# A change to a kernel

A Trainium2 kernel in raw Bass. Each change is traced through the code before it is run; then its result is given, and at the end why.

## The inputs

From the reference program:

~~~python
kernel_name = 'mk_decoder_postln_d1_seqx_r8_25c900'
~~~

The reference program's inputs, by name, type and shape:

~~~text
x: float32 [8, 256, 256]
ctx_512: float32 [8, 64, 64]
L0_attn_Wq: float32 [256, 256]
L0_attn_bq: float32 [256]
L0_attn_Wk: float32 [256, 256]
L0_attn_bk: float32 [256]
L0_attn_Wv: float32 [256, 256]
L0_attn_bv: float32 [256]
L0_attn_Wo: float32 [256, 256]
L0_attn_bo: float32 [256]
L0_attn_latent_keys: float32 [64, 256]
L0_xattn_Wq: float32 [2048, 256]
L0_xattn_w_kc_q: float32 [16, 128, 192]
L0_xattn_w_kc_kv: float32 [16, 128, 64]
L0_xattn_W_qr: float32 [16, 192, 64]
L0_xattn_W_kr: float32 [16, 64, 64]
L0_xattn_Wo: float32 [256, 2048]
L0_ffn_w1: float32 [1024, 256]
L0_ffn_g1: float32 [256]
L0_ffn_w2: float32 [1024, 256]
L0_ffn_g2: float32 [256]
L0_ffn_w3: float32 [256, 1024]
L0_ffn_g3: float32 [1024]
~~~

## The kernel

This version passes the check below. Parts that the changes do not touch are left out, as marked.

~~~python
from contextlib import ExitStack
import numpy as np
import concourse.bass as bass
from concourse import mybir
ALU = mybir.AluOpType
ACT = mybir.ActivationFunctionType
AX = mybir.AxisListType.X
F32 = mybir.dt.float32
BF16 = mybir.dt.bfloat16
P = 128
D = 256
KD = D // P
BATCH, SEQ = 8, 256
TILES = BATCH * SEQ // P
H = 16
HD = D // H
L = 64
WIDE = H * L
PAIRS = H // 2
TOPK = 4
DC, RR, DCQ, HK = 64, 64, 192, 128
FF = 1024
FC = FF // P
LN_EPS, RMS_EPS, QUANT_MIN = 1e-5, 1e-8, 1e-4
ROUND = 12582912.0
QMAX = 127.0
HALF_ATANH = 0.5493061443340549
SLOTS = TILES + 5
LOOP_FROM, LOOP_TO = 3, 7
def decoder_layer(nc, a, out):
    with ExitStack() as ctx:
        def sb(name, shape, dt=F32):
            return ctx.enter_context(nc.sbuf_tensor(name, shape, dt))
        def sems(*names):
            return [ctx.enter_context(nc.semaphore(n)) for n in names]
        x_sb = sb("x_sb", [P, TILES, D])
        xT = sb("xT", [P, BATCH, KD, SEQ])
        wqT1 = sb("wqT1", [P, KD, D])
        wvT1 = sb("wvT1", [P, KD, D])
        woT1 = sb("woT1", [P, KD, D])
        bqv = sb("bqv", [P, 2, KD])
        bo_row = sb("bo_row", [P, D])
        lat_k = sb("lat_k", [P, KD, 4 * L])
        lat_v = sb("lat_v", [P, PAIRS, 2 * HD])
        ident = sb("ident", [P, P])
        ones = sb("ones", [P, P])
        minus_half = sb("minus_half", [P, 4])
        kv_bd = sb("kv_bd", [P, BATCH, P])
        ctx_raw = sb("ctx_raw", [P, 2, BATCH * L])
        rope_sb = sb("rope_sb", [P, 2, L])
        kv_cur = sb("kv_cur", [P, P])
        A_sb = sb("A_sb", [P, PAIRS, D])
        C_sb = sb("C_sb", [P, PAIRS, D])
        wkrT = sb("wkrT", [RR, H, DC])
        wkckv = sb("wkckv", [P, H, DC])
        T2 = sb("T2", [P, H * DC])
        tern12 = sb("tern12", [P, 2, KD, FF], BF16)
        tern3 = sb("tern3", [P, FC, D], BF16)
        g12 = sb("g12", [P, 2, D])
        g3 = sb("g3", [P, FF])
        region_q = sb("region_q", [P, H * D])
        wqx = region_q[:, :].rearrange("p (h d) -> p h d", h=H)
        region_c = sb("region_c", [P, 2 * H * HK])
        wkcqT_a = region_c[:, 0:H * HK].rearrange("p (h k) -> p h k", h=H)
        wkcqT_b = region_c[0:DCQ - P, H * HK:2 * H * HK].rearrange("p (h k) -> p h k", h=H)
        region_o = sb("region_o", [P, H * D])
        woTx = region_o[:, :].rearrange("p (h d) -> p h d", h=H)
        w12_raw = region_o[:, :].rearrange("p (w k f) -> p w k f", w=2, k=KD)
        th = region_o[:, 0:FF]
        hh = region_o[:, FF:2 * FF]
        hg = region_o[:, 2 * FF:3 * FF]
        junk_h = region_o[:, 3 * FF:4 * FF]
        region_r = sb("region_r", [P, H * DCQ])
        wqrT = region_r[0:RR, :].rearrange("p (h q) -> p h q", h=H)
        P2_even_odd = [region_r[:, 0:WIDE], region_r[:, 2 * WIDE:3 * WIDE]]
        PT2 = region_r[:, WIDE:2 * WIDE].rearrange("p (c t) -> p c t", c=PAIRS)
        region_t = sb("region_t", [P, 2 * WIDE])
        T1a, T1b = region_t[:, 0:WIDE], region_t[0:DCQ - P, WIDE:2 * WIDE]
        B_sb = region_t[:, :].rearrange("p (k n) -> p k n", k=KD)
        V_sb = sb("V_sb", [P, PAIRS, D])
        w3_raw = V_sb
        QT = sb("QT", [P, KD, SEQ])
        Ls = sb("Ls", [P, WIDE])
        mask = sb("mask", [P, WIDE])
        m8 = sb("m8", [P, H, 8])
        d4 = sb("d4", [P, H, TOPK])
        r1 = sb("r1", [P, 2, H])
        PT1 = sb("PT1", [P, PAIRS, P])
        AT = sb("AT", [P, KD, P])
        xb = sb("xb", [P, D])
        y = [sb(f"y{k}", [P, D]) for k in (1, 2, 3)]
        x1 = [sb(f"x1_{k}", [P, D]) for k in range(2)]
        x2 = [sb(f"x2_{k}", [P, D]) for k in range(2)]
        x3 = [sb(f"x3_{k}", [P, D]) for k in range(2)]
        x1T = sb("x1T", [P, KD, P])
        m2 = sb("m2", [P, H])
        r2 = sb("r2", [P, 2, H])
        stats = sb("stats", [P, 3, 6])
        moments = sb("moments", [P, 3, 2])
        spread = sb("spread", [P, 4])
        rstd = sb("rstd", [P, 4])
        xg = sb("xg", [P, 2, D])
        junk_x = sb("junk_x", [P, D])
        sqx = sb("sqx", [P, 4])
        amax = sb("amax", [P, 2])
        cq = sb("cq", [P, 2])
        icq = sb("icq", [P, 2])
        sq = sb("sq", [P, 2])
        dq = sb("dq", [P, 2])
        tq = sb("tq", [P, 2, 2])
        xqT = sb("xqT", [P, 2 * KD, P], BF16)
        sqh = sb("sqh", [P, 1])
        ch = sb("ch", [P, 4])
        dq3 = sb("dq3", [P, 2])
        hqT = sb("hqT", [P, FC, P], BF16)
        atanh_q = sb("atanh_q", [P, 3])
        prep = sb("prep", [P, 10, 3])
        wide = [ctx.enter_context(nc.psum_tensor(f"wide{k}", [P, WIDE], F32)) for k in range(3)]
        small = [ctx.enter_context(nc.psum_tensor(f"small{k}", [P, 512], F32)) for k in range(2)]
        ld_s1, ld_x, ld_ctx, ld_a, ld_c, ld_g, ld_raw, stored = sems(
            "ld_s1", "ld_x", "ld_ctx", "ld_a", "ld_c", "ld_g", "ld_raw", "stored")
        ld_xT = sems(*[f"ld_xT{b}" for b in range(BATCH)])
        c_zero, c_ident, c_const, c_kv, c_chain, c_tern, c_mean = sems(
            "c_zero", "c_ident", "c_const", "c_kv", "c_chain", "c_tern", "c_mean")
        pre_mm, pre_ev, pre_abs, pre_sum, pre_ln, pre_lnin = sems(
            "pre_mm", "pre_ev", "pre_abs", "pre_sum", "pre_ln", "pre_lnin")
        (p_QT, p_x1T, p_xqT, p_L1, p_L2, p_z1, p_z2, p_e0, p_e1, p_PT1, p_WT, p_hT, p_O1, p_PT2,
         p_O2, p_O3) = sems(*("p_QT p_x1T p_xqT p_L1 p_L2 p_z1 p_z2 p_e0 p_e1 p_PT1 p_WT p_hT p_O1 "
                              "p_PT2 p_O2 p_O3").split())
        (a_QT, a_x1T, a_xqT, a_L1, a_e4, a_tanh, a_exp1, a_exp2, a_sqh, a_e0, a_e1, a_sqx, a_PT1,
         a_AT, a_hT, a_PT2) = sems(*("a_QT a_x1T a_xqT a_L1 a_e4 a_tanh a_exp1 a_exp2 a_sqh a_e0 "
                                     "a_e1 a_sqx a_PT1 a_AT a_hT a_PT2").split())
        (v_y1, v_y2, v_y3, v_st1, v_st2, v_st3, v_mom, v_var, v_x1, v_x2, v_x3, v_max8, v_d4,
         v_mask, v_sum1, v_rec1, v_max2, v_sub2, v_sum2, v_rec2, v_u, v_h, v_amax, v_ms, v_cq,
         v_icq, v_sq, v_dq, v_tqh, v_tq, v_quant, v_amaxh, v_msh, v_cqh, v_icqh, v_sqh, v_dqh,
         v_quanth) = sems(*("v_y1 v_y2 v_y3 v_st1 v_st2 v_st3 v_mom v_var v_x1 v_x2 v_x3 v_max8 v_d4 "
                            "v_mask v_sum1 v_rec1 v_max2 v_sub2 v_sum2 v_rec2 v_u v_h v_amax v_ms "
                            "v_cq v_icq v_sq v_dq v_tqh v_tq v_quant v_amaxh v_msh v_cqh v_icqh "
                            "v_sqh v_dqh v_quanth").split())
        (g_rstd, g_xb, g_d1, g_mr, g_P1, g_kv, g_xg, g_rx, g_hg, g_P2) = sems(
            *"g_rstd g_xb g_d1 g_mr g_P1 g_kv g_xg g_rx g_hg g_P2".split())
        def since(eng, sem, count):
            if not isinstance(count, int) or count > 0:
                eng.wait_ge(sem, count)
        def on(n, total=TILES):
            return not isinstance(n, int) or 0 <= n < total
        def upto(n, total=TILES):
            return min(n, total) if isinstance(n, int) else n
        def bank_free(eng, steady, *idle):
            for sem, count in (steady, *idle) if isinstance(steady[1], int) else (steady,):
                since(eng, sem, upto(count))
        def run(eng, slot, after={}):
            for t in range(2 * LOOP_FROM):
                slot(t // 2, t % 2)
                if t in after:
                    after[t]()
            with eng.Fori(LOOP_FROM, LOOP_TO) as i:
                slot(i, 0), slot(i, 1)
            for t in range(2 * LOOP_TO, SLOTS):
                slot(t // 2, t % 2)
        def heads(ap):
            return ap.rearrange("p (h l) -> p h l", h=H)
        def over_heads(column):
            return column.to_broadcast([P, H, L])
        block = ctx.enter_context(nc.Block())
        @block.sync
        def _(sp):
            sp.dma_start(wqT1[:], a["wqT1"]).then_inc(ld_s1, 16)
            sp.dma_start(xT[:, 0], a["xT"][:, 0]).then_inc(ld_xT[0], 16)
            sp.dma_start(bqv[:], a["bqv"]).then_inc(ld_s1, 16)
            sp.wait_ge(c_zero, 2)
            for q in range(P // HD):
                sp.dma_start(lat_k[HD * q:HD * (q + 1), :, L * (q % 4):L * (q % 4 + 1)],
                             a["latT"][HD * q:HD * (q + 1)]).then_inc(ld_s1, 16)
            for e in range(2):
                sp.dma_start(lat_v[L * e:L * (e + 1), :, HD * e:HD * (e + 1)],
                             a["lat"][:, :, e]).then_inc(ld_s1, 16)
            sp.dma_start(wvT1[:], a["wvT1"]).then_inc(ld_s1, 16)
            sp.dma_start(woT1[:], a["woT1"]).then_inc(ld_s1, 16)
            sp.dma_start(bo_row[:], a["bo"].to_broadcast([P, D])).then_inc(ld_s1, 16)
            sp.dma_start(w12_raw[:, 0], a["w1T"]).then_inc(ld_raw, 16)
            sp.dma_start(w12_raw[:, 1], a["w2T"]).then_inc(ld_raw, 16)
            sp.dma_start(w3_raw[:], a["w3T"]).then_inc(ld_raw, 16)
            sp.dma_start(wkrT[:], a["wkrT"]).then_inc(ld_a, 16)
            sp.dma_start(wqrT, a["wqrT"]).then_inc(ld_a, 16)
            sp.dma_start(ctx_raw[:], a["ctxT"]).then_inc(ld_ctx, 16)
            sp.dma_start(rope_sb[:], a["rope"]).then_inc(ld_ctx, 16)
            sp.dma_start(wkcqT_a, a["wkcqT"][0:P]).then_inc(ld_a, 16)
            sp.dma_start(wkcqT_b, a["wkcqT"][P:DCQ]).then_inc(ld_a, 16)
            sp.dma_start(wqx, a["wqx"]).then_inc(ld_a, 16)
            sp.dma_start(x_sb[:], a["x"]).then_inc(ld_x, 16)
            sp.dma_start(xT[:, 1], a["xT"][:, 1]).then_inc(ld_xT[1], 16)
            sp.dma_start(wkckv[:], a["wkckv"]).then_inc(ld_c, 16)
            sp.wait_ge(c_tern, 2)
            sp.dma_start(woTx, a["woTx"]).then_inc(ld_c, 16)
            for k, name in enumerate(("g1", "g2")):
                sp.dma_start(g12[:, k, :], a[name].to_broadcast([P, D])).then_inc(ld_g, 16)
            sp.dma_start(g3[:], a["g3"].to_broadcast([P, FF])).then_inc(ld_g, 16)
            for b in range(2, BATCH):
                sp.dma_start(xT[:, b], a["xT"][:, b]).then_inc(ld_xT[b], 16)
            def slot(i, p):
                b3 = 2 * i + p - 5
                if on(b3):
                    sp.wait_ge(v_x3, b3 + 1)
                    sp.dma_start(out[b3], x3[1 - p][:]).then_inc(stored, 16)
            run(sp, slot)
            sp.wait_ge(stored, 16 * TILES)
        @block.tensor
        def _(pe):
            def project_q(b):
                for g in range(KD):
                    for k in range(KD):
                        mm = pe.matmul(small[1][:, g * SEQ:(g + 1) * SEQ],
                                       wqT1[:, k, g * P:(g + 1) * P], xT[:, b, k, :],
                                       start=(k == 0), stop=(k == KD - 1))
                mm.then_inc(p_QT, 1)
            def slot(i, p):
                t = 2 * i + p
                n1, n2, n3, b1, b2, b3, q = t, t - 2, t - 4, t - 1, t - 3, t - 5, 1 - p
                if isinstance(i, int) and p == 0 and i < BATCH:
                    pe.wait_ge(ld_xT[i], 16)
                if on(b1):
                    bank_free(pe, (v_y2, b2), (v_y3, b3), (a_AT, b1))
                    for g in range(KD):
                        for k in range(KD):
                            pe.matmul(small[0][:, g * P:(g + 1) * P], wvT1[:, k, g * P:(g + 1) * P],
                                      xT[:, i - q, k, q * P:(q + 1) * P],
                                      start=(g == 0 and k == 0), stop=False, skip_group_check=True)
                    pe.wait_ge(g_P1, b1 + 1)
# ... lines 230 to 234 left out
                if on(n1):
                    pe.wait_ge(a_QT, i + 1)
                    bank_free(pe, (a_e0, upto(t - 1, 2 * BATCH)), (a_PT2, b2), (a_L1, n1))
                    for g in range(KD):
                        for j in range(2):
# ... lines 240 to 251 left out
                if on(n2):
                    pe.wait_ge(v_x1, n2 + 1)
                    if p == 0:
                        bank_free(pe, (a_QT, upto(i + 1, BATCH)), (a_xqT, n3), (v_y1, b1))
                    else:
                        bank_free(pe, (a_xqT, n3), (v_y1, b1), (a_QT, upto(i + 1, BATCH)))
                    for k in range(KD):
                        mm = pe.transpose(small[1][:, k * P:(k + 1) * P],
                                          x1[p][:, k * P:(k + 1) * P], ident[:])
                    mm.then_inc(p_x1T, 1)
                if on(b3):
                    pe.wait_ge(v_quanth, b3 + 1)
                    bank_free(pe, (a_e1, upto(t - 1, 2 * BATCH)), (v_u, n3), (a_hT, b3))
                    for c in range(FC):
                        mm = pe.transpose(wide[2][:, c * P:(c + 1) * P], hg[:, c * P:(c + 1) * P],
# ... lines 267 to 278 left out
                if on(b1):
                    pe.wait_ge(a_AT, b1 + 1)
                    bank_free(pe, (a_x1T, n2 + 1), (a_xqT, n3), (v_y1, b1),
                              (a_QT, upto(i + 1, BATCH)))
                    for g in range(KD):
                        mm = pe.matmul(small[1][:, 0:D], AT[:, g, :], woT1[:, g, :],
                                       start=(g == 0), stop=(g == KD - 1))
                    mm.then_inc(p_O1, 1)
# ... lines 287 to 293 left out
                if on(n3):
                    pe.wait_ge(v_quant, n3 + 1)
                    bank_free(pe, (v_y1, b1 + 1), (a_x1T, n2 + 1), (a_xqT, n3),
                              (a_QT, upto(i + 1, BATCH)))
                    for k in range(2 * KD):
                        mm = pe.transpose(small[1][:, k * P:(k + 1) * P],
                                          xg[:, k // KD, (k % KD) * P:(k % KD + 1) * P], ident[:])
                    mm.then_inc(p_xqT, 1)
                if on(b2):
                    pe.wait_ge(g_P2, b2 + 1)
                    bank_free(pe, (a_L1, n1 + 1), (a_e0, upto(t - 1, 2 * BATCH)), (a_PT2, b2))
                    for c in range(PAIRS):
                        mm = pe.transpose(wide[1][:, c * P:(c + 1) * P],
# ... lines 307 to 309 left out
                if on(n3):
                    pe.wait_ge(a_xqT, n3 + 1)
                    bank_free(pe, (a_hT, b3 + 1), (a_e1, upto(t - 1, 2 * BATCH)), (v_u, n3))
                    for w, sem in enumerate((p_z1, p_z2)):
                        if w == 1:
# ... lines 315 to 322 left out
                if on(b2):
# ... lines 324 to 326 left out
                    for c in range(PAIRS):
                        mm = pe.matmul(small[0][:, 0:D], PT2[:, c, :], V_sb[:, c, :],
                                       start=(c == 0), stop=(c == PAIRS - 1))
                    mm.then_inc(p_O2, 1)
                if p == 0 and on(i - 1, BATCH):
                    pe.wait_ge(g_kv, i)
                    bank_free(pe, (a_PT2, b2 + 1), (a_L1, n1 + 1), (a_e0, t - 1))
                    bank_free(pe, (v_u, n3 + 1), (a_hT, b3 + 1), (a_e1, t - 1))
                    for half, sem in enumerate((p_e0, p_e1)):
                        for c in range(PAIRS // 2):
                            mm = pe.matmul(wide[1 + half][:, c * D:(c + 1) * D], kv_cur[:],
                                           C_sb[:, half * PAIRS // 2 + c, :], start=True, stop=True)
                        mm.then_inc(sem, 1)
                if p == 1 and on(i, BATCH):
                    bank_free(pe, (a_PT2, b2 + 1), (a_L1, n1 + 1), (a_e0, t - 1))
                    bank_free(pe, (v_u, n3 + 1), (a_hT, b3 + 1), (a_e1, t - 1))
                    for k, sem in enumerate((p_e0, p_e1)):
                        for c in range(PAIRS):
                            mm = pe.matmul(wide[1 + k][:, c * P:(c + 1) * P],
                                           A_sb[:, c, k * P:(k + 1) * P], kv_bd[:, i, :],
                                           start=True, stop=True)
                        mm.then_inc(sem, 1)
                if p == 1 and on(i + 1, BATCH):
                    if isinstance(i, int):
                        pe.wait_ge(ld_xT[i + 1], 16)
                    bank_free(pe, (a_xqT, n3 + 1), (v_y1, b1 + 1), (a_x1T, n2 + 1), (a_QT, i + 1))
                    project_q(i + 1)
            def cross_weights():
                pe.wait_ge(ld_a, 16 * 5)
                pe.wait_ge(a_L1, 1)
                for half, (lo, hi) in enumerate(((0, P), (P, DCQ))):
                    for h in range(H):
                        mm = pe.matmul(wide[1 + half][0:hi - lo, h * DC:(h + 1) * DC],
                                       wqrT[:, h, lo:hi], wkrT[:, h, :], start=True, stop=True)
                    mm.then_inc(pre_mm, 1)
                pe.wait_ge(pre_ev, 2)
                for h in range(H):
                    pe.matmul(wide[0][:, h * DC:(h + 1) * DC], wkcqT_a[:, h, :],
                              T1a[:, h * DC:(h + 1) * DC], start=True, stop=False)
                    mm = pe.matmul(wide[0][:, h * DC:(h + 1) * DC], wkcqT_b[:, h, :],
                                   T1b[:, h * DC:(h + 1) * DC], start=False, stop=True)
                mm.then_inc(pre_mm, 1)
                pe.wait_ge(pre_ev, 3)
                for h in range(H):
                    c, e = divmod(h, 2)
                    mm = pe.matmul(wide[1 + c // 4][DC * e:DC * (e + 1), (c % 4) * D:(c % 4 + 1) * D],
                                   T2[:, h * DC:(h + 1) * DC], wqx[:, h, :], start=True, stop=True)
                mm.then_inc(pre_mm, 1)
                pe.wait_ge(pre_ev, 5)
                pe.wait_ge(c_mean, 1)
                pe.wait_ge(c_kv, 1)
            def output_weights():
                pe.wait_ge(ld_c, 16 * 2)
                for half in range(2):
                    pe.wait_ge((a_PT1, a_e0)[half], 1)
                    for h in range(half * H // 2, (half + 1) * H // 2):
                        c, e = divmod(h, 2)
                        mm = pe.matmul(wide[half][DC * e:DC * (e + 1), (c % 4) * D:(c % 4 + 1) * D],
                                       wkckv[:, h, :], woTx[:, h, :], start=True, stop=True)
                    mm.then_inc(pre_mm, 1)
                pe.wait_ge(pre_ev, 7)
            def ffn_sums():
                pe.wait_ge(pre_abs, 3)
                pe.matmul(small[0][:, 0:3], ones[:], prep[:, 0, :], start=True, stop=True
                          ).then_inc(pre_sum, 1)
            def first_weights():
                ffn_sums()
                cross_weights()
            pe.wait_ge(ld_s1, 16 * 15)
            pe.wait_ge(c_ident, 1)
            pe.wait_ge(ld_xT[0], 16)
            project_q(0)
            def loop_loads():
                pe.wait_ge(c_tern, 3)
                for b in range(LOOP_FROM, LOOP_TO + 1):
                    pe.wait_ge(ld_xT[b], 16)
            run(pe, slot, {0: first_weights, 1: output_weights, 3: loop_loads})
        @block.scalar
        def _(act):
            def copy_q(b):
                act.wait_ge(p_QT, b + 1)
                for g in range(KD):
                    ins = act.activation(QT[:, g, :], small[1][:, g * SEQ:(g + 1) * SEQ],
                                         ACT.Identity, bias=bqv[:, 0, g:g + 1])
                ins.then_inc(a_QT, 1)
            def slot(i, p):
                t = 2 * i + p
                n1, n2, n3, b1, b2, b3, q = t, t - 2, t - 4, t - 1, t - 3, t - 5, 1 - p
                if on(b1):
                    act.wait_ge(p_PT1, b1 + 1)
                    since(act, p_WT, b1)
                    act.activation(PT1[:], wide[0][:].rearrange("p (c t) -> p c t", c=PAIRS),
                                   ACT.Copy).then_inc(a_PT1, 1)
                if on(n1):
                    act.wait_ge(p_L1, n1 + 1)
                    since(act, p_PT1, n1)
                    for j in range(2):
                        ins = act.activation(
                            Ls[:].rearrange("p (g j n) -> p j g n", g=KD, j=2)[:, j],
                            wide[1][:, j * 512:(j + 1) * 512].rearrange("p (g n) -> p g n", g=KD),
                            ACT.Copy)
                    ins.then_inc(a_L1, 1)
                if on(b1):
                    act.wait_ge(p_WT, b1 + 1)
# ... lines 431 to 465 left out
                    act.wait_ge(v_tq, n3 + 1)
                    since(act, v_h, n3)
                    act.activation(th, wide[2][:], ACT.Tanh, scale=tq[:, p, 0:1]).then_inc(a_tanh, 1)
                    act.wait_ge(v_h, n3 + 1)
                    since(act, a_sqh, n3)
                    act.activation(junk_h, hh, ACT.Square, accum_out=sqh[:]).then_inc(a_sqh, 1)
                copy_spare(i, p, 0)
                if on(b2):
                    act.wait_ge(v_x2, b2 + 1)
                    since(act, a_sqx, b2)
                    act.activation(junk_x[:], x2[q][:], ACT.Square,
                                   accum_out=sqx[:, 0:1]).then_inc(a_sqx, 1)
                copy_spare(i, p, 1)
                if p == 1 and on(i + 1, BATCH):
                    copy_q(i + 1)
            def copy_spare(i, p, half):
                ready, copied = ((p_e0, a_e0), (p_e1, a_e1))[half]
                if p == 0 and on(i - 1, BATCH):
                    act.wait_ge(ready, 2 * i)
                    since(act, p_O2, 2 * i - 3)
                    act.activation(V_sb[:, half * 4:(half + 1) * 4, :],
                                   wide[1 + half][:].rearrange("p (c n) -> p c n", c=4),
                                   ACT.Copy).then_inc(copied, 1)
                if p == 1 and on(i, BATCH):
                    act.wait_ge(ready, 2 * i + 1)
                    act.activation(B_sb[:, half, :], wide[1 + half][:], ACT.Copy
                                   ).then_inc(copied, 1)
            def cross_weights():
                act.wait_ge(pre_mm, 1)
                act.activation(T1a, wide[1][:], ACT.Copy).then_inc(pre_ev, 1)
                act.wait_ge(pre_mm, 2)
                act.activation(T1b, wide[2][0:DCQ - P, :], ACT.Copy).then_inc(pre_ev, 1)
                act.wait_ge(pre_mm, 3)
                act.activation(T2[:], wide[0][:], ACT.Copy).then_inc(pre_ev, 1)
                act.wait_ge(pre_mm, 4)
                for half in range(2):
                    act.activation(A_sb[:, 4 * half:4 * half + 4, :],
                                   wide[1 + half][:].rearrange("p (c n) -> p c n", c=4),
                                   ACT.Copy).then_inc(pre_ev, 1)
            def output_weights():
                for half in range(2):
                    act.wait_ge(pre_mm, 5 + half)
                    act.activation(C_sb[:, 4 * half:4 * half + 4, :],
                                   wide[half][:].rearrange("p (c n) -> p c n", c=4),
                                   ACT.Copy).then_inc(pre_ev, 1)
                act.wait_ge(c_tern, 3)
            def ffn_sums():
                act.wait_ge(ld_raw, 16 * 3)
                for w in range(2):
                    act.activation(tern12[:, w].rearrange("p k f -> p (k f)"),
                                   w12_raw[:, w].rearrange("p k f -> p (k f)"), ACT.Abs,
                                   accum_out=prep[:, 0, w:w + 1]).then_inc(pre_abs, 1)
                act.activation(tern3[:].rearrange("p c d -> p (c d)"),
                               w3_raw[:].rearrange("p c d -> p (c d)"), ACT.Abs,
                               accum_out=prep[:, 0, 2:3]).then_inc(pre_abs, 1)
                act.wait_ge(pre_lnin, 1)
                act.activation(prep[:, 5, :], prep[:, 4, :], ACT.Ln).then_inc(pre_ln, 1)
            def first_weights():
                ffn_sums()
                cross_weights()
            act.wait_ge(ld_s1, 16 * 15)
            copy_q(0)
            run(act, slot, {0: first_weights, 1: output_weights})
        @block.vector
        def _(dve):
            def moments_of(k, n, sem_y, sem_st):
                dve.wait_ge(sem_y, n + 1)
                dve.bn_stats(stats[:, k, :], y[k][:]).then_inc(sem_st, 1)
                dve.wait_ge(c_zero, 3)
                dve.wait_ge(sem_st, n + 1)
                dve.bn_aggr(moments[:, k, :], stats[:, k, :]).then_inc(v_mom, 1)
            def slot(i, p):
                t = 2 * i + p
                n1, n2, n3, b1, b2, b3, q = t, t - 2, t - 4, t - 1, t - 3, t - 5, 1 - p
                if on(n1):
                    dve.wait_ge(a_L1, n1 + 1)
                    since(dve, g_d1, n1)
                if on(n3):
                    dve.wait_ge(v_sq, n3 + 1)
                    for k in range(2):
                        ins = dve.tensor_scalar(xg[:, k, :], xg[:, k, :], sq[:, k:k + 1], ROUND,
                                                ALU.mult, ALU.add)
                    ins.then_inc(v_quant, 1)
                if on(n1):
                    for h in range(H):
                        ins = dve.max(m8[:, h, :], Ls[:, h * L:(h + 1) * L])
                    ins.then_inc(v_max8, 1)
                    dve.wait_ge(v_max8, n1 + 1)
                    dve.tensor_tensor(d4[:], m8[:, :, 0:TOPK],
                                      m8[:, :, 0:1].to_broadcast([P, H, TOPK]), ALU.subtract
                                      ).then_inc(v_d4, 1)
                    since(dve, g_P1, n1)
# ... lines 558 to 625 left out
                for k, (n, dst, sem) in enumerate(((b1, x1, v_x1), (b2, x2, v_x2), (b3, x3, v_x3))):
                    if on(n):
                        if k == 0:
                            since(dve, p_x1T, n - 1)
                        if k == 2:
                            since(dve, stored, 16 * n)
                        dve.tensor_scalar(dst[q][:], y[k][:], moments[:, k, 0:1], rstd[:, k:k + 1],
                                          ALU.subtract, ALU.mult).then_inc(sem, 1)
# ... lines 634 to 671 left out
            def link(ins):
                chain[0] += 1
                ins.then_inc(c_chain, 1)
                dve.wait_ge(c_chain, chain[0])
# ... lines 676 to 698 left out
                link(dve.tensor_scalar(small_s, mean, RMS_EPS, HALF_ATANH, ALU.add, ALU.mult))
                link(dve.tensor_scalar(low, small_s, -1.0, None, ALU.mult))
            def ternary_weights():
                for w, (raw, dst) in enumerate(((w12_raw[:, 0], tern12[:, 0]),
                                                (w12_raw[:, 1], tern12[:, 1]), (w3_raw[:], tern3[:]))):
                    raw, dst = (v.rearrange("p a b -> p (a b)") for v in (raw, dst))
                    link(dve.tensor_scalar(dst, raw, prep[:, 9, w:w + 1], None, ALU.is_lt))
                    dve.scalar_tensor_tensor(dst, raw, prep[:, 8, w:w + 1], dst, ALU.is_gt,
                                             ALU.subtract).then_inc(c_tern, 1)
            def rope():
                dve.wait_ge(ld_ctx, 16 * 2)
                ctx3 = [ctx_raw[:, r, :].rearrange("p (b l) -> p b l", b=BATCH) for r in range(2)]
                for r in range(2):
                    table = rope_sb[:, r:r + 1, :].to_broadcast([P, BATCH, L])
                    link(dve.tensor_tensor(ctx3[r], ctx3[r], table, ALU.mult))
                dve.wait_ge(c_zero, 3)
                for e in range(2):
                    r = slice(e * L, (e + 1) * L)
                    ins = dve.tensor_tensor(kv_bd[r, :, e * L:(e + 1) * L], ctx3[0][r], ctx3[1][r],
                                            ALU.add)
                ins.then_inc(c_kv, 1)
            def first_weights():
                rope()
                atanh_weights()
                ternary_weights()
            link(dve.memset(moments[:], 1.0))
            link(dve.memset(spread[:], 1.0))
            dve.wait_ge(ld_s1, 16 * 15)
            run(dve, slot, {0: first_weights})
        @block.gpsimd
        def _(pool):
            def slot(i, p):
                t = 2 * i + p
                n1, n2, n3, b1, b2, b3, q = t, t - 2, t - 4, t - 1, t - 3, t - 5, 1 - p
                if p == 0 and on(i - 1, BATCH):
                    since(pool, p_e1, 2 * i - 2)
                    pool.tensor_copy(kv_cur[:], kv_bd[:, i - 1, :]).then_inc(g_kv, 1)
                if on(b1):
                    since(pool, v_y1, b1)
                    pool.tensor_tensor(xb[:], x_sb[:, b1, :], bo_row[:], ALU.add).then_inc(g_xb, 1)
                if on(n1):
                    pool.wait_ge(v_mask, n1 + 1)
                    pool.tensor_tensor(heads(Ls[:]), heads(Ls[:]), over_heads(m8[:, :, 0:1]),
                                       ALU.subtract).then_inc(g_d1, 1)
                    pool.wait_ge(v_rec1, n1 + 1)
                    pool.tensor_tensor(heads(mask[:]), heads(mask[:]),
                                       over_heads(r1[:, 1, :].rearrange("p (h o) -> p h o", o=1)),
                                       ALU.mult).then_inc(g_mr, 1)
                    pool.wait_ge(g_mr, n1 + 1)
                    pool.wait_ge(a_exp1, n1 + 1)
                    pool.tensor_tensor(Ls[:], Ls[:], mask[:], ALU.mult).then_inc(g_P1, 1)
                if on(n3):
                    pool.wait_ge(v_h, n3 + 1)
                    since(pool, p_hT, n3)
                    pool.tensor_tensor(hg, hh, g3[:], ALU.mult).then_inc(g_hg, 1)
                if on(b1) or on(b2) or on(b3):
                    pool.wait_ge(v_var, t)
                    pool.tensor_tensor(rstd[:], spread[:], minus_half[:], ALU.pow
                                       ).then_inc(g_rstd, 1)
                if on(b2):
                    pool.wait_ge(v_x2, b2 + 1)
                    since(pool, p_xqT, b2)
                    pool.tensor_tensor(xg[:], x2[q][:].rearrange("p (o d) -> p o d", o=1)
                                       .to_broadcast([P, 2, D]), g12[:], ALU.mult).then_inc(g_xg, 1)
                    pool.wait_ge(v_ms, b2 + 1)
                    pool.tensor_tensor(sqx[:, 2:3], sqx[:, 1:2], minus_half[:, 0:1], ALU.pow
                                       ).then_inc(g_rx, 1)
                if on(n2):
                    pool.wait_ge(v_rec2, n2 + 1)
                    pool.tensor_tensor(heads(P2_even_odd[p]), heads(P2_even_odd[p]),
                                       over_heads(r2[:, 1, :].rearrange("p (h o) -> p h o", o=1)),
                                       ALU.mult).then_inc(g_P2, 1)
            pool.memset(lat_k[:], 0.0).then_inc(c_zero, 1)
            pool.memset(lat_v[:], 0.0).then_inc(c_zero, 1)
            pool.memset(kv_bd[:], 0.0).then_inc(c_zero, 1)
            pool.memset(ident[:], 0.0).then_inc(c_const, 1)
            pool.memset(ones[:], 1.0).then_inc(c_const, 1)
            pool.memset(minus_half[:], -0.5).then_inc(c_const, 1)
            pool.wait_ge(c_const, 3)
            pool.affine_select(out=ident[:], in_=ident[:], compare_op=ALU.not_equal, fill=1.0,
                               base=0, pattern=[[-1, P]], channel_multiplier=1).then_inc(c_ident, 1)
            pool.wait_ge(ld_x, 16)
            pool.wait_ge(ld_s1, 16 * 15)
            def loaded():
                pool.wait_ge(c_kv, 1)
                pool.wait_ge(ld_g, 16 * 3)
            run(pool, slot, {1: loaded})
def rope_tables():
    inv_freq = (1.0 / (10000.0 ** (np.arange(0, DC, 2, dtype=np.float32) / np.float32(DC))
                       .astype(np.float32))).astype(np.float32)
    freqs = np.arange(L, dtype=np.float32)[:, None] * inv_freq[None, :]
    sin = np.repeat(np.sin(freqs.astype(np.float64)), 2, axis=-1).astype(np.float32)
    cos = np.repeat(np.cos(freqs.astype(np.float64)), 2, axis=-1).astype(np.float32)
    sin[:, :DC // 2] = -sin[:, :DC // 2]
    return np.ascontiguousarray(np.stack([np.tile(cos.T, (2, 1)), np.tile(sin.T, (2, 1))], axis=1))
def layouts(v):
    x = v["x"]
    ctx = v["ctx_512"].reshape(BATCH * L, DC).T
    rot = np.concatenate([ctx[DC // 2:], ctx[:DC // 2]])
    def chunked(w):
        return w.reshape(-1, P, w.shape[1]).transpose(1, 0, 2)
    lat = v["L0_attn_latent_keys"]
    return {
        "x": x.reshape(TILES, P, D).transpose(1, 0, 2),
        "xT": x.reshape(BATCH, SEQ, KD, P).transpose(3, 0, 2, 1),
        "wqT1": chunked(v["L0_attn_Wq"].T), "wvT1": chunked(v["L0_attn_Wv"].T),
        "woT1": chunked(v["L0_attn_Wo"].T),
        "bqv": np.stack([v["L0_attn_bq"].reshape(KD, P).T, v["L0_attn_bv"].reshape(KD, P).T], 1),
        "bo": v["L0_attn_bo"].reshape(1, D),
        "latT": chunked(lat.T), "lat": lat.reshape(L, PAIRS, 2, HD),
        "ctxT": np.tile(np.stack([ctx, rot], 1), (2, 1, 1)),
        "wkrT": v["L0_xattn_W_kr"].transpose(2, 0, 1), "wqrT": v["L0_xattn_W_qr"].transpose(2, 0, 1),
        "wkcqT": v["L0_xattn_w_kc_q"].transpose(2, 0, 1),
        "wqx": v["L0_xattn_Wq"].reshape(H, HK, D).transpose(1, 0, 2),
        "wkckv": v["L0_xattn_w_kc_kv"].transpose(1, 0, 2),
        "woTx": v["L0_xattn_Wo"].T.reshape(H, HK, D).transpose(1, 0, 2),
        "w1T": chunked(v["L0_ffn_w1"].T), "w2T": chunked(v["L0_ffn_w2"].T),
        "w3T": chunked(v["L0_ffn_w3"].T),
        "g1": v["L0_ffn_g1"].reshape(1, D), "g2": v["L0_ffn_g2"].reshape(1, D),
        "g3": v["L0_ffn_g3"].reshape(1, FF),
        "rope": rope_tables(),
    }
def kernel(**inputs):
# ... lines 822 to 825 left out
    for name, value in layouts({k: np.asarray(v) for k, v in inputs.items()}).items():
        value = np.ascontiguousarray(value)
        arrays[f"in_{name}"] = value
        args[name] = nc.dram_tensor(f"in_{name}", value.shape, mybir.dt.from_np(value.dtype),
                                    kind="ExternalInput").ap()
    out = nc.dram_tensor("out_x", (TILES, P, D), F32, kind="ExternalOutput").ap()
    decoder_layer(nc, args, out)
    r = run_bass_kernel_spmd(nc, [arrays], core_ids=[0])
    return r.results[0]["out_x"].reshape(BATCH, SEQ, D)
~~~

## The check

Each version is built for the chip and then run in the instruction-level simulator with its race detector on. The run must end, and the outputs must be finite and agree with the reference within bounds. A version can fail by a data race, a semaphore race, a deadlock, NaN or inf, wrong values, a read of memory that it has not written, or a refusal by the build. The simulator fills memory that was never written with NaN and refuses most reads of bytes that still belong to an earlier tile.

## Change 1, to the kernel above

~~~diff
--- before.py
+++ after.py
@@ -60,11 +60,11 @@
         g3 = sb("g3", [P, FF])
         region_q = sb("region_q", [P, H * D])
         wqx = region_q[:, :].rearrange("p (h d) -> p h d", h=H)
+        woTx = region_q[:, :].rearrange("p (h d) -> p h d", h=H)
         region_c = sb("region_c", [P, 2 * H * HK])
         wkcqT_a = region_c[:, 0:H * HK].rearrange("p (h k) -> p h k", h=H)
         wkcqT_b = region_c[0:DCQ - P, H * HK:2 * H * HK].rearrange("p (h k) -> p h k", h=H)
         region_o = sb("region_o", [P, H * D])
-        woTx = region_o[:, :].rearrange("p (h d) -> p h d", h=H)
         w12_raw = region_o[:, :].rearrange("p (w k f) -> p w k f", w=2, k=KD)
         th = region_o[:, 0:FF]
         hh = region_o[:, FF:2 * FF]
@@ -117,8 +117,9 @@
         prep = sb("prep", [P, 10, 3])
         wide = [ctx.enter_context(nc.psum_tensor(f"wide{k}", [P, WIDE], F32)) for k in range(3)]
         small = [ctx.enter_context(nc.psum_tensor(f"small{k}", [P, 512], F32)) for k in range(2)]
-        ld_s1, ld_x, ld_ctx, ld_a, ld_c, ld_g, ld_raw, stored = sems(
-            "ld_s1", "ld_x", "ld_ctx", "ld_a", "ld_c", "ld_g", "ld_raw", "stored")
+        ld_t, ld_s1, ld_x, ld_ctx, ld_a, ld_c, ld_g, ld_raw, stored = sems(
+            "ld_t", "ld_s1", "ld_x", "ld_ctx", "ld_a", "ld_c", "ld_g",
+            "ld_raw", "stored")
         ld_xT = sems(*[f"ld_xT{b}" for b in range(BATCH)])
         c_zero, c_ident, c_const, c_kv, c_chain, c_tern, c_mean = sems(
             "c_zero", "c_ident", "c_const", "c_kv", "c_chain", "c_tern", "c_mean")
@@ -165,6 +166,10 @@
         block = ctx.enter_context(nc.Block())
         @block.sync
         def _(sp):
+            sp.dma_start(wkrT[:], a["wkrT"]).then_inc(ld_t, 16)
+            sp.dma_start(wqrT, a["wqrT"]).then_inc(ld_t, 16)
+            sp.dma_start(wkcqT_a, a["wkcqT"][0:P]).then_inc(ld_t, 16)
+            sp.dma_start(wkcqT_b, a["wkcqT"][P:DCQ]).then_inc(ld_t, 16)
             sp.dma_start(wqT1[:], a["wqT1"]).then_inc(ld_s1, 16)
             sp.dma_start(xT[:, 0], a["xT"][:, 0]).then_inc(ld_xT[0], 16)
             sp.dma_start(bqv[:], a["bqv"]).then_inc(ld_s1, 16)
@@ -175,28 +180,27 @@
             for e in range(2):
                 sp.dma_start(lat_v[L * e:L * (e + 1), :, HD * e:HD * (e + 1)],
                              a["lat"][:, :, e]).then_inc(ld_s1, 16)
+            sp.dma_start(w12_raw[:, 0], a["w1T"]).then_inc(ld_raw, 16)
+            sp.dma_start(w12_raw[:, 1], a["w2T"]).then_inc(ld_raw, 16)
+            sp.dma_start(w3_raw[:], a["w3T"]).then_inc(ld_raw, 16)
+            sp.dma_start(wqx, a["wqx"]).then_inc(ld_a, 16)
+            sp.dma_start(ctx_raw[:], a["ctxT"]).then_inc(ld_ctx, 16)
+            sp.dma_start(rope_sb[:], a["rope"]).then_inc(ld_ctx, 16)
             sp.dma_start(wvT1[:], a["wvT1"]).then_inc(ld_s1, 16)
             sp.dma_start(woT1[:], a["woT1"]).then_inc(ld_s1, 16)
             sp.dma_start(bo_row[:], a["bo"].to_broadcast([P, D])).then_inc(ld_s1, 16)
-            sp.dma_start(w12_raw[:, 0], a["w1T"]).then_inc(ld_raw, 16)
-            sp.dma_start(w12_raw[:, 1], a["w2T"]).then_inc(ld_raw, 16)
-            sp.dma_start(w3_raw[:], a["w3T"]).then_inc(ld_raw, 16)
-            sp.dma_start(wkrT[:], a["wkrT"]).then_inc(ld_a, 16)
-            sp.dma_start(wqrT, a["wqrT"]).then_inc(ld_a, 16)
-            sp.dma_start(ctx_raw[:], a["ctxT"]).then_inc(ld_ctx, 16)
-            sp.dma_start(rope_sb[:], a["rope"]).then_inc(ld_ctx, 16)
-            sp.dma_start(wkcqT_a, a["wkcqT"][0:P]).then_inc(ld_a, 16)
-            sp.dma_start(wkcqT_b, a["wkcqT"][P:DCQ]).then_inc(ld_a, 16)
-            sp.dma_start(wqx, a["wqx"]).then_inc(ld_a, 16)
-            sp.dma_start(x_sb[:], a["x"]).then_inc(ld_x, 16)
             sp.dma_start(xT[:, 1], a["xT"][:, 1]).then_inc(ld_xT[1], 16)
+            sp.dma_start(x_sb[:, 0:2], a["x"][:, 0:2]).then_inc(ld_x, 16)
+            sp.dma_start(x_sb[:, 2:TILES], a["x"][:, 2:TILES]).then_inc(ld_x, 16)
             sp.dma_start(wkckv[:], a["wkckv"]).then_inc(ld_c, 16)
-            sp.wait_ge(c_tern, 2)
+            sp.wait_ge(pre_mm, 4)
             sp.dma_start(woTx, a["woTx"]).then_inc(ld_c, 16)
+            for b in range(2, 4):
+                sp.dma_start(xT[:, b], a["xT"][:, b]).then_inc(ld_xT[b], 16)
             for k, name in enumerate(("g1", "g2")):
                 sp.dma_start(g12[:, k, :], a[name].to_broadcast([P, D])).then_inc(ld_g, 16)
             sp.dma_start(g3[:], a["g3"].to_broadcast([P, FF])).then_inc(ld_g, 16)
-            for b in range(2, BATCH):
+            for b in range(4, BATCH):
                 sp.dma_start(xT[:, b], a["xT"][:, b]).then_inc(ld_xT[b], 16)
             def slot(i, p):
                 b3 = 2 * i + p - 5
@@ -351,9 +355,8 @@
                         pe.wait_ge(ld_xT[i + 1], 16)
                     bank_free(pe, (a_xqT, n3 + 1), (v_y1, b1 + 1), (a_x1T, n2 + 1), (a_QT, i + 1))
                     project_q(i + 1)
-            def cross_weights():
-                pe.wait_ge(ld_a, 16 * 5)
-                pe.wait_ge(a_L1, 1)
+            def side_weights():
+                pe.wait_ge(ld_t, 16 * 4)
                 for half, (lo, hi) in enumerate(((0, P), (P, DCQ))):
                     for h in range(H):
                         mm = pe.matmul(wide[1 + half][0:hi - lo, h * DC:(h + 1) * DC],
@@ -366,6 +369,9 @@
                     mm = pe.matmul(wide[0][:, h * DC:(h + 1) * DC], wkcqT_b[:, h, :],
                                    T1b[:, h * DC:(h + 1) * DC], start=False, stop=True)
                 mm.then_inc(pre_mm, 1)
+            def score_weights():
+                pe.wait_ge(ld_a, 16)
+                pe.wait_ge(a_L1, 1)
                 pe.wait_ge(pre_ev, 3)
                 for h in range(H):
                     c, e = divmod(h, 2)
@@ -391,9 +397,11 @@
                           ).then_inc(pre_sum, 1)
             def first_weights():
                 ffn_sums()
-                cross_weights()
-            pe.wait_ge(ld_s1, 16 * 15)
-            pe.wait_ge(c_ident, 1)
+                score_weights()
+                pe.wait_ge(ld_s1, 16 * 15)
+                pe.wait_ge(c_ident, 1)
+            side_weights()
+            pe.wait_ge(ld_s1, 16 * 12)
             pe.wait_ge(ld_xT[0], 16)
             project_q(0)
             def loop_loads():
@@ -490,13 +498,14 @@
                     act.wait_ge(ready, 2 * i + 1)
                     act.activation(B_sb[:, half, :], wide[1 + half][:], ACT.Copy
                                    ).then_inc(copied, 1)
-            def cross_weights():
+            def side_weights():
                 act.wait_ge(pre_mm, 1)
                 act.activation(T1a, wide[1][:], ACT.Copy).then_inc(pre_ev, 1)
                 act.wait_ge(pre_mm, 2)
                 act.activation(T1b, wide[2][0:DCQ - P, :], ACT.Copy).then_inc(pre_ev, 1)
                 act.wait_ge(pre_mm, 3)
                 act.activation(T2[:], wide[0][:], ACT.Copy).then_inc(pre_ev, 1)
+            def score_weights():
                 act.wait_ge(pre_mm, 4)
                 for half in range(2):
                     act.activation(A_sb[:, 4 * half:4 * half + 4, :],
@@ -522,8 +531,9 @@
                 act.activation(prep[:, 5, :], prep[:, 4, :], ACT.Ln).then_inc(pre_ln, 1)
             def first_weights():
                 ffn_sums()
-                cross_weights()
-            act.wait_ge(ld_s1, 16 * 15)
+                score_weights()
+            side_weights()
+            act.wait_ge(ld_s1, 16 * 12)
             copy_q(0)
             run(act, slot, {0: first_weights, 1: output_weights})
         @block.vector
@@ -723,7 +733,6 @@
                 ternary_weights()
             link(dve.memset(moments[:], 1.0))
             link(dve.memset(spread[:], 1.0))
-            dve.wait_ge(ld_s1, 16 * 15)
             run(dve, slot, {0: first_weights})
         @block.gpsimd
         def _(pool):
@@ -777,12 +786,13 @@
             pool.wait_ge(c_const, 3)
             pool.affine_select(out=ident[:], in_=ident[:], compare_op=ALU.not_equal, fill=1.0,
                                base=0, pattern=[[-1, P]], channel_multiplier=1).then_inc(c_ident, 1)
-            pool.wait_ge(ld_x, 16)
-            pool.wait_ge(ld_s1, 16 * 15)
+            def first_loads():
+                pool.wait_ge(ld_x, 16 * 2)
+                pool.wait_ge(ld_s1, 16 * 15)
             def loaded():
                 pool.wait_ge(c_kv, 1)
                 pool.wait_ge(ld_g, 16 * 3)
-            run(pool, slot, {1: loaded})
+            run(pool, slot, {0: first_loads, 1: loaded})
 def rope_tables():
     inv_freq = (1.0 / (10000.0 ** (np.arange(0, DC, 2, dtype=np.float32) / np.float32(DC))
                        .astype(np.float32))).astype(np.float32)
~~~

### Trace

1. The hunks, in order.
   - `woTx` becomes a view of `region_q` (shared with `wqx`) instead of `region_o`.
   - Semaphore `ld_t` is added.
   - SP: four loads (`wkrT`, `wqrT`, both `wkcqT`) go first, on `ld_t`. The raw FFN weights, `wqx`, context and rope move between `lat_v` and `wvT1`. `x_sb` is split into two loads. The wait before `woTx` becomes `pre_mm >= 4`. xT 2..3 go ahead of the g loads.
   - PE: `cross_weights` splits into `side_weights` (before the slots) and `score_weights` (after slot 0). The start wait becomes `ld_s1 >= 16 * 12`; the full 15 and `c_ident` move after slot 0.
   - ACT: the same split and the same 12.
   - DVE: its `ld_s1` wait is removed.
   - Pool: its load waits move to `first_loads` after slot 0, with `ld_x` at 32.

2. `woTx` over `wqx`. Does the load overwrite weights still being read? `pre_mm` gets two increments from the wqr/wkr halves, one from the T2 product, and its fourth from the last matmul reading `wqx[:, h, :]`. PE matmuls complete in program order, so `sp.wait_ge(pre_mm, 4)` closes the overwrite. The old reason for `c_tern >= 2` was `w12_raw` in `region_o`, which `woTx` no longer touches.

3. `region_o` still holds `w12_raw` and later `th`, `hh`, `hg`. ACT first writes `th` at t=4, after `act.wait_ge(c_tern, 3)` in `output_weights`. `c_tern` counts DVE instructions that read the raw weights, so those reads are done. `V_sb`, aliased by `w3_raw`, is first written by `copy_spare` at i=1, t=2, also after that wait.

4. Could the new SP wait deadlock? PE's fourth `pre_mm` needs slot 0, `pre_abs >= 3`, `ld_a >= 16` and `a_L1 >= 1`. Their loads (`ld_raw`, `wqx`, `xT[:, 0]`, `ld_s1`) are all issued before the SP wait. `c_zero >= 2` comes from Pool memsets before its waits. Slot 1 needs `ld_xT[1]`, also earlier on SP. PE's `ld_c >= 32` in `output_weights` follows its own fourth increment, so no cycle appears. `score_weights` then waits `c_mean` and `c_kv`; rope's `ld_ctx` loads are also issued early.

5. `side_weights`, PSUM and buffers. PE waits `ld_t >= 64`, which is all four loads and nothing else on that semaphore. It writes `wide[1]` and `wide[2]`; ACT copies to `T1a`, `T1b`, and PE waits `pre_ev >= 2` before the T2 product into `wide[0]`. Slot 0 then writes logits to `wide[1]`, already drained. ACT's T2 copy of `wide[0]` precedes `copy_q(0)` in ACT's program. `score_weights` waits `pre_ev >= 3` before it reads T2, and `a_L1 >= 1` before it overwrites `wide[1]`. The bank order holds.

6. `ld_s1`, counted. Increments in SP order: `wqT1` 1, `bqv` 1, `lat_k` P // HD = 128 / 16 = 8, `lat_v` 2, giving 12. Then, on the same semaphore, `wvT1`, `woT1`, `bo_row`, giving 15. Total 240. The old start waits asked for 240, which only all fifteen can make. The new ones ask `pe.wait_ge(ld_s1, 16 * 12)`, that is 192.

7. Can the last three contribute to 192? Between the twelfth and the thirteenth, SP issues `w12_raw`, `w3_raw`, `wqx`, context and rope loads, then `wvT1`, with no SP wait among them. So all fifteen can be in flight together. The Trainium skill's DMA page states that each engine taking part posts its own +1 and that completion is not FIFO per issuing engine. It warns that two DMAs in flight on one semaphore let a count pass before the earlier one has landed.

   Example: one engine is late on `lat_v`, so the first twelve give 191. Another engine finishes its share of `wvT1` and posts +1. The value is 192, yet one share of `lat_v` has not landed.

8. What follows from that wait? PE goes straight to `ld_xT[0] >= 16` and `project_q(0)`, which reads `wqT1[:, k, g * P:(g + 1) * P]`. ACT passes the same 192 and reads `bqv[:, 0, g:g + 1]` in `copy_q`. `ld_xT[0]` does not cover `bqv`, which SP issues after `xT[:, 0]`. PE's full wait `ld_s1, 16 * 15` comes in `first_weights`, after slot 0. Before those reads, nothing printed separates the twelve needed loads from the three later ones. Is it closed by the six intervening loads? They take time but order nothing; a semaphore wait would be needed, and SP has none there. The wait can therefore be met by different sets of increments.

9. Could the same pattern affect the other split semaphores? `ld_x` at 32 is its full total. `ld_a` at 16 has a single load. `ld_raw` at 48, `ld_ctx` at 32, `ld_g` at 48 and `ld_c` at 32 are full totals. Each `ld_xT[b]` has one load. Only `ld_s1` is waited on below its total.

10. Removed and delayed waits. Pool in slot 0 runs only the n1 part, on `Ls`, `m8`, `mask` and `r1`; `x_sb` and `bo_row` are first read at t=1, after `first_loads`. PE's transposes with `ident` and its use of `wvT1` begin at t=1, after the moved waits. The printed DVE lines read no `ld_s1` buffer directly; lines 558 to 625 and parts of slot are left out and are not guessed at.

11. Weighing. Aliasing, PSUM reuse and progress hold on the printed lines. The fault is the 192 threshold on a semaphore with 240 in flight, met at the first wait of PE and ACT after `side_weights`. Its consequence would be a read of `bqv` racing a load, but the ambiguous wait precedes that read. The forecast is a semaphore race on `ld_s1`; the remaining doubt is whether the checker treats loads on one queue as finishing in order.

Verdict before the run: it fails with a semaphore race (chance of passing: 17 in 100).

### Result

The version failed with a semaphore race.

~~~text
SemaphoreRace: PE (I-207) waits for semaphore $101 ld_s1 >= 192, which can be met by SP (I-56) (incremented it to 16), SP (I-58) (incremented it to 32), SP (I-60) (incremented it to 48), SP (I-61) (incremented it to 64), SP (I-62) (incremented it to 80), SP (I-63) (incremented it to 96), SP (I-64) (incremented it to 112), SP (I-65) (incremented it to 128), SP (I-66) (incremented it to 144), SP (I-67) (incremented it to 160), SP (I-68) (incremented it to 176), SP (I-69) (incremented it to 192) and also by SP (I-61) (incremented it to 64), SP (I-62) (incremented it to 80), SP (I-63) (incremented it to 96), SP (I-64) (incremented it to 112), SP (I-65) (incremented it to 128), SP (I-66) (incremented it to 144), SP (I-67) (incremented it to 160), SP (I-68) (incremented it to 176), SP (I-69) (incremented it to 192), SP (I-76) (incremented it to 208), SP (I-77) (incremented it to 224), SP (I-78
~~~

## Trying a fix

Steps 6 to 8 found it. I-207 is the PE start wait for 192; I-56 to I-69 are the twelve needed loads, I-76 and I-77 are `wvT1` and `woT1`. The text is cut at I-78, which fits `bo_row`. Those three need another semaphore.

~~~diff
--- before.py
+++ after.py
@@ -118,6 +118,6 @@
         wide = [ctx.enter_context(nc.psum_tensor(f"wide{k}", [P, WIDE], F32)) for k in range(3)]
         small = [ctx.enter_context(nc.psum_tensor(f"small{k}", [P, 512], F32)) for k in range(2)]
-        ld_t, ld_s1, ld_x, ld_ctx, ld_a, ld_c, ld_g, ld_raw, stored = sems(
-            "ld_t", "ld_s1", "ld_x", "ld_ctx", "ld_a", "ld_c", "ld_g",
+        ld_t, ld_s1, ld_v, ld_x, ld_ctx, ld_a, ld_c, ld_g, ld_raw, stored = sems(
+            "ld_t", "ld_s1", "ld_v", "ld_x", "ld_ctx", "ld_a", "ld_c", "ld_g",
             "ld_raw", "stored")
         ld_xT = sems(*[f"ld_xT{b}" for b in range(BATCH)])
@@ -187,7 +187,7 @@
             sp.dma_start(ctx_raw[:], a["ctxT"]).then_inc(ld_ctx, 16)
             sp.dma_start(rope_sb[:], a["rope"]).then_inc(ld_ctx, 16)
-            sp.dma_start(wvT1[:], a["wvT1"]).then_inc(ld_s1, 16)
-            sp.dma_start(woT1[:], a["woT1"]).then_inc(ld_s1, 16)
-            sp.dma_start(bo_row[:], a["bo"].to_broadcast([P, D])).then_inc(ld_s1, 16)
+            sp.dma_start(wvT1[:], a["wvT1"]).then_inc(ld_v, 16)
+            sp.dma_start(woT1[:], a["woT1"]).then_inc(ld_v, 16)
+            sp.dma_start(bo_row[:], a["bo"].to_broadcast([P, D])).then_inc(ld_v, 16)
             sp.dma_start(xT[:, 1], a["xT"][:, 1]).then_inc(ld_xT[1], 16)
             sp.dma_start(x_sb[:, 0:2], a["x"][:, 0:2]).then_inc(ld_x, 16)
@@ -397,8 +397,8 @@
                           ).then_inc(pre_sum, 1)
             def first_weights():
+                pe.wait_ge(c_ident, 1)
                 ffn_sums()
                 score_weights()
-                pe.wait_ge(ld_s1, 16 * 15)
-                pe.wait_ge(c_ident, 1)
+                pe.wait_ge(ld_v, 16 * 3)
             side_weights()
             pe.wait_ge(ld_s1, 16 * 12)
@@ -789,5 +789,5 @@
             def first_loads():
                 pool.wait_ge(ld_x, 16 * 2)
-                pool.wait_ge(ld_s1, 16 * 15)
+                pool.wait_ge(ld_v, 16 * 3)
             def loaded():
                 pool.wait_ge(c_kv, 1)
~~~

`ld_s1` now totals 192 and `ld_v` 48, and every printed wait on either asks for its total. PE and Pool wait for `ld_v` before their first use at t=1. The moved `c_ident` wait also orders Pool's memset of `ones` before `ffn_sums`; Pool needs nothing from PE for it, so no cycle arises. One more semaphore is taken. What remains is a fault hidden behind the first, for instance around left-out DVE lines. Chance of passing: 85 in 100.

The patched version passed the check.

The run confirms that with `wvT1`, `woT1` and `bo_row` on `ld_v` the race is gone and nothing behind it fails; the patched version was not run on a chip. The patch cures the fault and keeps the change's load order. The three loads did not strictly need another semaphore: an SP wait for `ld_s1` at 192 before `wvT1` would also order their increments after the twelve that the waits count, but it would hold SP there. The earlier `c_ident` wait rode along, and it gives up that wait's place after `ffn_sums` and `score_weights`.

## Why change 1 failed

The rule that decides is in the message (a wait must not be open to different sets of increments) and on the Trainium skill's DMA page (loads in flight on one semaphore can fill its count early). Before the change, the start waits asked for the full total of `ld_s1`, which only all its loads together can reach. By the DMA page a chip could read stale bias too (not run).

The trace in hindsight. Steps 6 and 7 decided it, and step 8 carried it to the reads; all three hold.

The message settles the doubt in step 11: the checker does not take loads on one queue as finishing in order. Its example uses whole loads, while step 7 used single engine shares; the DMA page supports the finer form on a chip.

Step 10 set the left-out DVE lines aside. The patched version also lacks the DVE wait and keeps the Pool load waits after slot 0, so in the simulator these do no harm. Step 10 is true of `ident` but passes over `ones`, which `ffn_sums` reads before the `c_ident` wait as change 1 placed it. No printed line orders Pool's memset of `ones` before that read; a left-out line may. The aliasing and progress findings of steps 2 to 5 fit that pass as well.

To carry over. When a wait for loads is lowered to cover only the first few, check that no later load in flight increments the same semaphore, unless its issuer waited for the first few before issuing it. Issue order on one queue does not decide which loads fill the count.
